# A change to a kernel

A Trainium2 kernel in raw Bass. Each change is traced through the code before it is run; then its result is given, and at the end why.

## The inputs

The reference program's inputs, by name, type and shape:

~~~text
L0_attn_a_x: float32 [16, 256, 128]
L0_attn_a_Wq: float32 [128, 128]
L0_attn_a_bq: float32 [128]
L0_attn_a_Wk: float32 [128, 128]
L0_attn_a_bk: float32 [128]
L0_attn_a_Wv: float32 [128, 128]
L0_attn_a_bv: float32 [128]
L0_attn_b_w_tor: float32 [128, 128]
L0_attn_b_b_tor: float32 [128]
L0_attn_b_in_proj_w: float32 [384, 128]
L0_attn_b_in_proj_b: float32 [384]
L0_attn_b_out_w: float32 [128, 128]
L0_attn_b_out_b: float32 [128]
L0_ffn_Wr: float32 [128, 8]
L0_ffn_Wg: float32 [8, 128, 512]
L0_ffn_Wu: float32 [8, 128, 512]
L0_ffn_Wd: float32 [8, 512, 128]
~~~

## The kernel

This version passes the check below. Parts that the changes do not touch are left out, as marked.

~~~python
from contextlib import ExitStack
import numpy as np
import concourse.bass as bass
from concourse import mybir
F32 = mybir.dt.float32
F32R = mybir.dt.float32r
BF16 = mybir.dt.bfloat16
I32 = mybir.dt.int32
U32 = mybir.dt.uint32
ALU = mybir.AluOpType
ACT = mybir.ActivationFunctionType
X = mybir.AxisListType.X
P = 128
ROWS, POSITIONS, D = 16, 256, 128
TOKENS = ROWS * POSITIONS
TILES = TOKENS // P
HEADS, HD = 16, 8
SCALE = 1.0 / float(np.sqrt(np.float32(HD)))
EPS = 1e-5
BATCH = 4
TB = BATCH * P
QUADS = TILES // BATCH
PAIRS = TILES // 2
EXPERTS, HIDDEN, TOPK = 8, 512, 2
CHUNKS = HIDDEN // P
DEPTH_SCALE = float(1.0 / np.sqrt(12))
REGION = TOKENS + P
STEPS = 71
# ... lines 29 to 36 stand in the diff
    p = np.arange(P)
    c[:, C_IDENT:C_UPPER] = np.eye(P)
    c[:, C_UPPER:C_BIAS] = p[:, None] < p[None, :]
    key = np.arange(32)
    same = (p[:, None] // 16) % 2 == key[None, :] // 16
    turn = (key[None, :] % 16 - p[:, None] % 16) % 16
    near = (turn == 0).astype(np.float32) + (turn == 1) + (turn == 15)
    c[:, C_BIAS:C_EYE] = np.where(same, near, np.float32(-1e30))
    c[:, C_EYE:C_EXPERT] = p[:, None] % 32 == key[None, :]
    c[:, C_EXPERT:C_BASE] = np.arange(EXPERTS)
# ... lines 47 to 55 stand in the diff
        self.sem, self.per = sem, per
    def start(self, eng):
        eng.sem_inc(self.sem, 2 * self.per)
    def wait(self, eng, n, part=None):
        eng.wait_ge(self.sem, n * self.per + (2 * self.per + (self.per if part is None else part)))
    def before(self, eng, n, back):
        eng.wait_ge(self.sem, n * self.per + (3 - back) * self.per)
def settle(k, eng):
    eng.sem_inc(k.idle, 1)
def emptied(eng, sem, n, s, per):
    if s >= 2:
        eng.wait_ge(sem, (n - s % 2) * (per // 2))
# ... lines 68 to 78 left out
def allocate(nc, ctx):
    k = Kernel()
    k.nc = nc
    def sb(name, shape, dt=F32):
        return ctx.enter_context(nc.sbuf_tensor(name, shape, dt))
    k.idle = ctx.enter_context(nc.semaphore("idle"))
    k.used = []
    k.clearing = set()
    def sem(name):
        num = next(n for n in nc.free_semaphores if n not in k.clearing)
        k.used.append(nc.alloc_semaphore(name, num=num))
        return k.used[-1]
    k.sem = sem
    k.wide = [ctx.enter_context(nc.psum_tensor(f"wide{i}", [P, 1024], F32)) for i in range(4)]
    k.bank = [k.wide[i // 2][:, i % 2 * 512:(i % 2 + 1) * 512] for i in range(8)]
    k.stream = sb("stream", [P, TILES, ROW])
    k.const = sb("const", [P, C_END])
    k.ident = k.const[:, C_IDENT:C_UPPER]
    k.upper = sb("upper", [P, P], BF16)
# ... lines 98 to 104 stand in the diff
    k.region = sb("region", [P, EXPERTS], BF16)
    k.wv = [sb("wv_a", [P, D]), sb("wv_b", [P, D])]
    k.wout = sb("wout", [P, D])
    k.wr = sb("wr", [P, EXPERTS])
    k.cols = sb("cols", [P, 4])
    k.rows = sb("rows", [P, D])
# ... lines 111 to 115 left out
def setup(k, d):
    nc = k.nc
    weighed, loaded, staged, folded, bias_there, bias_spread, bias_folded, cleared, evened, summed, parted = (
        k.sem(f"setup_{x}") for x in (
# ... lines 120 to 122 left out
    with ExitStack() as ctx:
        sb = lambda name, shape: ctx.enter_context(nc.sbuf_tensor(f"setup_{name}", shape, F32))
        raw = sb("raw", [P, 6, D])
        cols = sb("cols", [P, 6])
# ... lines 127 to 131 left out
        part = ctx.enter_context(nc.sbuf_tensor("setup_part", [P, 3, D], BF16))
        rest = sb("rest", [P, 2, D])
        spare = sb("spare", [P, SPARE, ROW])
        block = ctx.enter_context(nc.Block(no_gpsimd_drain=True))
# ... lines 136 to 141 left out
        def _(sp):
            for dst, src in first:
                sp.dma_start(dst, src).then_inc(weighed, 16)
            for dst, src in fixed:
                sp.dma_start(dst, src).then_inc(loaded, 16)
            sp.wait_ge(staged, 2)
            for j in range(SPARE):
                sp.dma_start(d.routed[EXPERTS * REGION + j * P:EXPERTS * REGION + (j + 1) * P, :],
                             spare[:, j, :]).then_inc(cleared, 16)
            sp.wait_ge(loaded, 16 * len(fixed))
            sp.wait_ge(cleared, 16 * SPARE)
        @block.tensor
        def _(pe):
            pe.wait_ge(weighed, 16 * len(first))
            nc.tensor.matmul(psF[:, 0:3 * D], raw[:, TORUS, :], raw[:, Q:V + 1, :], start=True, stop=True)
            for j, w in enumerate((Q, K, V)):
                last = nc.tensor.matmul(psB[:, j:j + 1], raw[:, w, :], cols[:, TORUS:TORUS + 1], start=True, stop=True)
            last.then_inc(folded, 1)
            pe.wait_ge(evened, 1)
            nc.tensor.matmul(psE[:, 0:EXPERTS], even[:, :], wr[:, :], start=True, stop=True).then_inc(summed, 1)
            pe.wait_ge(bias_spread, 1)
            nc.tensor.matmul(psB[:, P:2 * P], spread[:, :], k.wout[:, :], start=True, stop=True).then_inc(bias_folded, 1)
        @block.vector
        def _(dve):
# ... lines 166 to 171 left out
                last = nc.vector.memset(empty[:, :, D + 2:ROW], 0.0)
            last.then_inc(staged, 1)
            nc.vector.memset(k.offset[:, :], 0.0)
            dve.wait_ge(weighed, 16 * len(first))
# ... lines 176 to 187 stand in the diff
            nc.vector.tensor_tensor(bias[:, :], psB[:, 2:3], cols[:, V:V + 1], ALU.add).then_inc(bias_there, 1)
            nc.vector.tensor_tensor(k.cols[:, 3:4], psB[:, 1:2], cols[:, K:K + 1], ALU.add).then_inc(bias_there, 1)
# ... lines 190 to 196 stand in the diff
                                  psF[:, 2 * D:3 * D].rearrange("p (i g e) -> p g i e", g=4, e=HD))
            dve.wait_ge(summed, 1)
            nc.vector.tensor_tensor(k.wr[:, :], wr[:, :], psE[:, 0:EXPERTS], ALU.subtract)
            dve.wait_ge(bias_folded, 1)
            nc.vector.tensor_tensor(row[:, :], row[:, :], psB[:, P:2 * P], ALU.add).then_inc(parted, 1)
# ... lines 202 to 214 left out
def crossed(ap, n, tiles):
    return ap.rearrange("(s b m t) c -> m b s (t c)", s=ROWS, b=8, t=tiles)[bass.ds(n, 1)].rearrange("m b s x -> (m b) s x")
def make_table(k, dve, r, ps):
    nc = k.nc
    links = [0]
    def then(ins):
        ins.then_inc(r.table_sem, 1)
        links[0] += 1
        dve.wait_ge(r.table_sem, links[0])
    dve.wait_ge(r.totals, 1)
    then(nc.vector.tensor_copy(r.count_i[:, :], ps[:, 0:EXPERTS]))
    then(nc.vector.tensor_scalar(r.tiles_i[:, :], r.count_i[:, :], P - 1, None, ALU.add))
    then(nc.vector.tensor_scalar(r.tiles_i[:, :], r.tiles_i[:, :], 7, None, ALU.arith_shift_right))
    then(nc.vector.tensor_copy(r.tiles_f[:, :], r.tiles_i[:, :]))
    nc.vector.tensor_scalar(r.jump[:, :], r.tiles_f[:, :], -float(P), float(REGION), ALU.mult, ALU.add)
    then(nc.vector.tensor_tensor_scan(r.upto[:, :], r.tiles_f[:, :], k.tails[:, 0, 0:EXPERTS], 0.0, ALU.add, ALU.add))
    steps = k.const[:, C_STEP:C_ROOT]
    wide = [P, STEPS, EXPERTS]
# ... lines 233 to 238 stand in the diff
    nc.vector.tensor_copy(k.table[:, 0:STEPS, 0], r.row_f[0:1, :])
    nc.vector.memset(r.capped, 0.0)
    then(nc.vector.memset(k.table[:, STEPS:, 0], 0))
    then(nc.vector.tensor_scalar(r.capped[:, BEHIND:BEHIND + STEPS], k.step_expert[0:1, :], float(EXPERTS - 1), None, ALU.min))
    nc.vector.scalar_tensor_tensor(k.table[:, :, 1], r.capped[:, 0:STEPS + BEHIND], float(EXPERTS),
                                   r.capped[:, BEHIND:STEPS + 2 * BEHIND], ALU.mult, ALU.add)
def counted(k, tag, *names):
    return [k.sem(f"{tag}_{x}") for x in names]
def first_layer(k, d):
    nc = k.nc
    tag = "la"
    BLK = 64
# ... lines 251 to 253 left out
    scored, peaked, shifted, flat, risen, mixed, mixed_copied, flipped, inverted, divided, based, summed = counted(
# ... lines 255 to 257 left out
     seen_there, ranked, spotted, placed) = counted(
        k, tag, "stat2", "moments2", "rooted2", "part_rooted2", "normed2", "turned2", "copied2", "logits", "taken", "topped",
        "indexed", "hot", "picked", "seen", "ranked", "spotted", "placed")
    (staged0, staged1, staged2, staged3, weights_high, weights_low, wd_loaded, sent, kept, tails, totals, table_sem, gap, gap_scaled, risen2, cleared,
     o_cleared, weighed) = counted(
# ... lines 263 to 266 left out
    psP, psO, psX = k.bank[4:6], k.bank[6], k.bank[7]
    EARLY = {-4: (0,), -2: (1,), -1: (2, 3), 1: (4, 5), 2: (6, 7)}
    with ExitStack() as ctx:
        sb = lambda name, shape, dt=F32: ctx.enter_context(nc.sbuf_tensor(f"{tag}_{name}", shape, dt))
        two = lambda name, shape, dt=F32: [sb(f"{name}{u}", shape, dt) for u in range(2)]
        each = lambda name, shape: [sb(f"{name}{c}", shape) for c in range(QUADS)]
        stats, mom, root_in, rstd, nmr = (each(x, s) for x, s in (
# ... lines 274 to 276 left out
        norm = sb("norm", [P, BATCH, D])
# ... lines 278 to 284 left out
        side = sb("side", [P, TB])
# ... lines 286 to 290 left out
        hot = two("hot", [P, BATCH, TOPK, EXPERTS])
        both = two("both", [P, BATCH + 1, EXPERTS], BF16)
        spot = sb("spot", [P, BATCH, TOPK, EXPERTS])
        place = sb("place", [P, TILES, TOPK], U32)
        less, rise, total = (two(x, [P, BATCH]) for x in ("less", "rise", "total"))
        stage = [sb(f"stage{u}", [P, HIDDEN]) for u in range(4)]
# ... lines 297 to 302 stand in the diff
        block = ctx.enter_context(nc.Block(no_gpsimd_drain=True))
        @block.sync
        def _(sp):
            def weight(s):
                if s >= 4:
                    sp.wait_ge(weights_low, s - 3)
                sp.dma_start(stage[s % 4][:, :], (d.wg, d.wu)[s % 2][s // 2, :, :]).then_inc(staged[s % 4], 16)
            def keep(c):
                sp.wait_ge(summed, 2 * c + 2)
                sp.dma_start(d.kept[c * TB:(c + 1) * TB, :].rearrange("(t p) c -> p t c", p=P),
                             k.stream[:, c * BATCH:(c + 1) * BATCH, 0:D]).then_inc(kept, 16)
            for s in range(4):
                weight(s)
            for p in range(2 * QUADS + 4):
                c = p // 2
                if 2 * p + 4 < 2 * EXPERTS:
                    weight(2 * p + 4)
                    weight(2 * p + 5)
                if p < EXPERTS:
                    sp.dma_start(k.wd[:, p, :, :], d.wd[p, :, :].rearrange("(j p) c -> p j c", p=P)).then_inc(wd_loaded, 16)
                if p % 2 and 0 <= c - 1 < QUADS:
                    keep(c - 1)
            sp.wait_ge(table_sem, 1)
            for e in range(0, EXPERTS, 2):
                end = sp.value_load(r.count_i[0:1, e:e + 1], min_val=0, max_val=TOKENS)
                sp.dma_start(d.routed[bass.ds(end + e * REGION, P), :], k.tails[:, e, :]).then_inc(tails, 16)
            sp.wait_ge(tails, 16 * EXPERTS)
            sp.wait_ge(kept, 16 * QUADS)
            sp.wait_ge(wd_loaded, 16 * EXPERTS)
        @block.gpsimd
        def _(pool):
            for u in range(2):
                last = nc.gpsimd.memset(stand[u][:, :, :, :, :], 0.0)
            last.then_inc(cleared, 1)
            pool.wait_ge(cleared, 1)
            def root1(c):
                pool.wait_ge(moments, c + 1)
                nc.gpsimd.tensor_scalar(root_in[c][:, 0, :], mom[c][:, :, 1], EPS, None, ALU.add)
                nc.gpsimd.tensor_scalar(root_in[c][:, 1, :], mom[c][:, :, 0], -1.0, None, ALU.mult).then_inc(part_rooted, 1)
# ... lines 342 to 345 left out
                nc.gpsimd.tensor_tensor(nmr[c][:, :], root_in[c][:, 1, :], rstd[c][:, :], ALU.mult).then_inc(rooted, 1)
            def root2(c):
                u = c % 2
                pool.wait_ge(moments2, c + 1)
                rows = k.stream[:, c * BATCH:(c + 1) * BATCH, :]
                nc.gpsimd.tensor_scalar(root_in2[u][:, 0, :], mom2[u][:, :, 1], EPS, None, ALU.add)
                nc.gpsimd.tensor_scalar(root_in2[u][:, 1, :], mom2[u][:, :, 0], -1.0, None, ALU.mult).then_inc(part_rooted2, 1)
# ... lines 353 to 356 left out
                nc.gpsimd.tensor_tensor(rows[:, :, D + 5], root_in2[u][:, 1, :], rows[:, :, D + 4], ALU.mult).then_inc(rooted2, 1)
            def bias_values(c):
                pool.wait_ge(normed, c + 1)
                tile = k.stream[:, c * BATCH:(c + 1) * BATCH, 0:D]
                nc.gpsimd.tensor_tensor(tile, tile, k.rows[:, :].unsqueeze(1).to_broadcast([P, BATCH, D]), ALU.add)\
                    .then_inc(based, 1)
# ... lines 363 to 367 left out
            def dispatch(t):
                if t % BATCH == 0:
                    pool.wait_ge(placed, t // BATCH + 1)
                for j in range(TOPK):
                    pool.indirect_dma_start(d.routed[:, :], bass.IndirectOffsetOnAxis(ap=place[:, t, j:j + 1], axis=0),
                                            k.stream[:, t, :], None).then_inc(sent, 16)
# ... lines 374 to 392 left out
            pool.wait_ge(sent, 16 * TOPK * TILES)
        @block.tensor
        def _(pe):
            pe.wait_ge(o_cleared, 1)
# ... lines 397 to 424 left out
            def turn_x2(c):
                pe.wait_ge(summed, 2 * c + 2)
# ... lines 427 to 543 left out
        def _(dve):
# ... lines 545 to 651 left out
            def weigh(c):
# ... lines 653 to 656 left out
                nc.vector.reciprocal(total[u][:, :], total[u][:, :]).then_inc(weighed, 1)
# ... lines 658 to 689 left out
        def _(act):
# ... lines 691 to 699 left out
            def out_xT(c):
# ... lines 701 to 703 left out
                nc.scalar.activation(xT[c % 2][:, :], psP[0], ACT.Copy).then_inc(copied, 1)
            def out_q(c):
# ... lines 706 to 708 left out
                nc.scalar.activation(qT[:, :], psX, ACT.Identity, bias=k.cols[:, 0:1]).then_inc(q_out, 1)
# ... lines 710 to 727 left out
            def out_x2T(c):
# ... lines 729 to 731 left out
                nc.scalar.activation(x2T[:, :], psP[0], ACT.Copy).then_inc(copied2, 1)
            def rise_up(p, gp, w):
# ... lines 734 to 736 left out
                nc.scalar.activation(probT[p % 2][gp][w][:, :], psP[w], ACT.Exp).then_inc(risen, 1)
            def out_side(p):
# ... lines 739 to 741 left out
                nc.scalar.activation(side[:, :], psO, ACT.Copy).then_inc(mixed_copied, 1)
# ... lines 743 to 748 left out
            act.wait_ge(cleared, 2)
# ... lines 750 to 779 left out
            for e in range(1, EXPERTS, 2):
                end = act.value_load(r.count_i[0:1, e:e + 1], min_val=0, max_val=TOKENS)
                act.dma_start(d.routed[bass.ds(end + e * REGION, P), :], k.tails[:, e, :]).then_inc(tails, 16)
def second_layer(k, d):
    nc = k.nc
    tag = "lb"
    BLK = 32
    (stat, moments, rooted, part_rooted, normed, turned, copied, q_ready, q_out, k_ready, k_out, v_ready, v_out) = counted(
        k, tag, "stat", "moments", "rooted", "part_rooted", "normed", "turned", "copied", "q_ready", "q_out", "k_ready",
        "k_out", "v_ready", "v_out")
# ... lines 790 to 810 stand in the diff
        stats2, mom2, root_in2 = (two(x, s) for x, s in (
            ("stats2", [P, BATCH, 6]), ("mom2", [P, BATCH, 2]), ("root_in2", [P, BATCH])))
        norm = sb("norm", [P, BATCH, D])
        xT, qT = two("xT", [P, TB]), sb("qT", [P, TB])
        x2T = sb("x2T", [P, TB])
        kz = two("kz", [P, 4, TB])
        stand = two("stand", [P, BATCH, 4, 4, 4 * (HD + 1)])
# ... lines 818 to 821 left out
        side = sb("side", [P, TB])
# ... lines 823 to 828 left out
        hot = two("hot", [P, BATCH, TOPK, EXPERTS])
        both = two("both", [P, BATCH + 1, EXPERTS], BF16)
        spot = sb("spot", [P, BATCH, TOPK, EXPERTS])
        place = sb("place", [P, TILES, TOPK], U32)
        less, rise, total = (two(x, [P, BATCH]) for x in ("less", "rise", "total"))
# ... lines 834 to 839 stand in the diff
        block = ctx.enter_context(nc.Block(no_gpsimd_drain=True))
        def probT(c, gp, w):
            if w == 0:
                return (probT00, probT10)[gp]
# ... lines 844 to 862 stand in the diff
            for u in range(2):
                last = nc.gpsimd.memset(stand[u][:, :, :, :, :], 0.0)
            last.then_inc(cleared, 1)
            pool.wait_ge(cleared, 1)
            def root1(c):
# ... lines 868 to 870 left out
                nc.gpsimd.tensor_scalar(root_in[u][:, 1, :], mom[u][:, :, 0], -1.0, None, ALU.mult).then_inc(part_rooted, 1)
# ... lines 872 to 877 left out
                nc.gpsimd.tensor_tensor(nmr[u][:, :], root_in[u][:, 1, :], rstd[u][:, :], ALU.mult).then_inc(rooted, 1)
            def root2(c):
                u = c % 2
                pool.wait_ge(moments2, c + 1)
                nc.gpsimd.tensor_tensor(k.stream[:, c * BATCH:(c + 1) * BATCH, D + 4], root_in2[u][:, :],
                                        k.const[:, C_ROOT:C_TOKEN].to_broadcast([P, BATCH]), ALU.pow).then_inc(rooted2, 1)
            def dispatch(t):
                c = t // BATCH
                if t % BATCH == 0:
                    pool.wait_ge(placed, c + 1)
# ... lines 888 to 892 left out
                for j in range(TOPK):
                    pool.indirect_dma_start(d.routed[:, :], bass.IndirectOffsetOnAxis(ap=place[:, t, j:j + 1], axis=0),
                                            k.stream[:, t, :], None).then_inc(sent, 16)
# ... lines 896 to 907 left out
            pool.wait_ge(sent, 16 * TOPK * TILES)
        @block.tensor
        def _(pe):
# ... lines 911 to 915 left out
            pe.wait_ge(o_cleared, 1)
# ... lines 917 to 945 left out
            def turn_x2(c):
                pe.wait_ge(summed, c + 1)
# ... lines 948 to 995 left out
            def turn(c, gp, w):
# ... lines 997 to 1007 left out
                elif w == 0:
                    if c >= 2:
                        pe.wait_ge(summed, c - 1)
# ... lines 1011 to 1042 left out
            def turn_back(c):
                pe.wait_ge(divided, 2 * c + 2)
                pe.wait_ge(risen, min(4 * (c + 2) + 1, 4 * QUADS))
                if c == QUADS - 1:
                    pe.wait_ge(summed, c)
                for t in range(BATCH):
                    last = nc.tensor.transpose(psP[0][:, t * P:(t + 1) * P], mix[c % 2][:, t, :], k.ident)
                last.then_inc(back, 1)
            def map_out(c):
                pe.wait_ge(back_copied, c + 1)
# ... lines 1053 to 1057 left out
                last.then_inc(mapped, 1)
# ... lines 1059 to 1103 left out
        @block.vector
        def _(dve):
            nc.vector.memset(psO, 0.0).then_inc(o_cleared, 1)
            nc.vector.memset(both[0][:, BATCH, :], 0.0)
            dve.wait_ge(cleared, 1)
            for u in range(2):
# ... lines 1110 to 1128 stand in the diff
                    dve.wait_ge(rooted, c - 1)
                for t in range(BATCH):
                    last = nc.vector.bn_aggr(mom[u][:, t, :], stats[u][:, t, :])
                last.then_inc(moments, 1)
            def measure2(c):
                u = c % 2
                dve.wait_ge(summed, c + 1)
# ... lines 1136 to 1145 left out
                nc.vector.tensor_scalar(root_in2[u][:, :], mom2[u][:, :, 1], EPS, None, ALU.add).then_inc(moments2, 1)
# ... lines 1147 to 1158 left out
            def divide(c, w):
# ... lines 1160 to 1163 left out
                nc.vector.reciprocal(inverse, out[:, :, :, HD]).then_inc(inverted, 1)
                dve.wait_ge(inverted, o + 1)
                if c >= 2:
                    dve.wait_ge(back, c - 1)
                nc.vector.tensor_tensor(mix[c % 2][:, 2 * w:2 * w + 2, :].rearrange("p t (i g e) -> p (t i) g e", g=4, e=HD),
                                        out[:, :, :, 0:HD], inverse.unsqueeze(3).to_broadcast([P, 8, 4, HD]), ALU.mult)\
                    .then_inc(divided, 1)
# ... lines 1171 to 1177 stand in the diff
                    .then_inc(taken, 1)
            def route(c):
                u = c % 2
                dve.wait_ge(taken, c + 1)
# ... lines 1182 to 1190 left out
                nc.vector.tensor_tensor(
                    hot[u][:, :, :, :], index[:, :, 0:TOPK].unsqueeze(3).to_broadcast([P, BATCH, TOPK, EXPERTS]),
                    number.unsqueeze(1).unsqueeze(1).to_broadcast([P, BATCH, TOPK, EXPERTS]), ALU.is_equal).then_inc(hot_there, 1)
# ... lines 1194 to 1197 left out
                nc.vector.tensor_tensor(both[u][:, 0:BATCH, :], hot[u][:, :, 0, :], hot[u][:, :, 1, :], ALU.add).then_inc(picked, 1)
# ... lines 1199 to 1206 left out
            def scale_gap(c):
# ... lines 1208 to 1213 left out
                nc.vector.tensor_tensor(less[u][:, :], less[u][:, :], rstd2, ALU.mult).then_inc(gap_scaled, 1)
            def spot_ranks(c):
# ... lines 1216 to 1218 left out
                nc.vector.tensor_tensor(spot[:, :, :, :], hot[u][:, :, :, :],
                                        rank.unsqueeze(2).to_broadcast([P, BATCH, TOPK, EXPERTS]), ALU.mult).then_inc(spotted, 1)
            def find_places(c):
# ... lines 1222 to 1226 left out
                with nc.allow_low_precision(reason="one term of each sum is not zero, a whole number"):
                    nc.vector.tensor_reduce(place[:, c * BATCH:(c + 1) * BATCH, :], spot[:, :, :, :], X, ALU.add)\
                        .then_inc(placed, 1)
            def weigh(c):
                u = c % 2
                dve.wait_ge(risen2, c + 1)
                nc.vector.tensor_scalar(total[u][:, :], rise[u][:, :], 1.0, None, ALU.add).then_inc(weighed, 1)
                dve.wait_ge(weighed, 3 * c + 1)
                nc.vector.reciprocal(total[u][:, :], total[u][:, :]).then_inc(weighed, 1)
# ... lines 1236 to 1238 left out
            for c in range(-5, QUADS + 4):
# ... lines 1240 to 1256 left out
                    measure1(c + 4)
                if 0 <= c - 2 < QUADS:
                    divide(c - 2, 1)
                if 0 <= c < QUADS:
# ... lines 1261 to 1268 stand in the diff
                    shift(c, 1)
                if 0 <= c - 3 < QUADS:
                    scale_gap(c - 3)
            make_table(k, dve, r, psX)
        @block.scalar
        def _(act):
            nc.scalar.activation(k.warm[:, 4:8], k.warm[:, 0:4], ACT.Exp)
            def normalise1(c):
                u = c % 2
                act.wait_ge(rooted, c + 1)
# ... lines 1279 to 1285 stand in the diff
                act.wait_ge(turned, c + 1)
                if c >= 2:
                    act.wait_ge(v_ready, c - 1)
                nc.scalar.activation(xT[c % 2][:, :], psP[0], ACT.Copy).then_inc(copied, 1)
            def out_q(c):
# ... lines 1291 to 1293 left out
                nc.scalar.activation(qT[:, :], psX, ACT.Identity, bias=k.cols[:, 2:3]).then_inc(q_out, 1)
# ... lines 1295 to 1302 left out
            def out_v(c):
# ... lines 1304 to 1306 left out
                for j in range(4):
                    rows = slice(BLK * j, BLK * (j + 1))
# ... lines 1309 to 1312 left out
            def out_x2T(c):
# ... lines 1314 to 1316 left out
                nc.scalar.activation(x2T[:, :], psP[1], ACT.Copy).then_inc(copied2, 1)
            def out_back(c):
                act.wait_ge(back, c + 1)
                if c >= 1:
                    act.wait_ge(mapped, c)
                nc.scalar.activation(mixT[:, :], psP[0], ACT.Copy).then_inc(back_copied, 1)
            def rise_up(c, gp, w):
# ... lines 1324 to 1328 left out
                nc.scalar.activation(probT(c, gp, w)[:, :], psP[w], ACT.Exp).then_inc(risen, 1)
            def out_side(c, w):
# ... lines 1331 to 1334 left out
                nc.scalar.activation(side[:, :], psO, ACT.Copy).then_inc(mixed_copied, 1)
# ... lines 1336 to 1338 left out
            act.wait_ge(cleared, 2)
# ... lines 1340 to 1366 left out
            act.wait_ge(table_sem, 1)
            for e in range(1, EXPERTS, 2):
                end = act.value_load(r.count_i[0:1, e:e + 1], min_val=0, max_val=TOKENS)
                act.dma_start(d.routed[bass.ds(end + e * REGION, P), :], k.tails[:, e, :]).then_inc(tails, 16)
# ... lines 1371 to 1376 stand in the diff
    loaded = [k.sem(f"moe_{tag}_loaded{u}") for u in range(4)]
    placed, weighed, normed = sem("placed"), sem("weighed"), sem("normed")
    stored = [k.sem(f"moe_{tag}_stored{u}") for u in range(2)]
    psG, psU = k.bank[0:2], k.bank[2:4]
    psH, psX, psY = k.bank[4], k.bank[5:7], k.bank[7]
    FIRST, PASSES = 4, (STEPS - 6) // 4
    with ExitStack() as ctx:
        sb = lambda name, shape, dt=F32: ctx.enter_context(nc.sbuf_tensor(f"moe_{tag}_{name}", shape, dt))
        rows = [sb(f"rows{u}", [P, ROW]) for u in range(4)]
        place = [sb(f"place{u}", [P, 1], U32) for u in range(4)]
        other = [sb(f"other{u}", [P, 1]) for u in range(4)]
# ... lines 1388 to 1394 left out
        block = ctx.enter_context(nc.Block(no_gpsimd_drain=True))
        @block.sync
        def _(sp):
            def step(n, s):
                row = sp.value_load(k.table[0:1, bass.ds(n, 1), 0:1].rearrange("p a c -> p (a c)"), min_val=0, max_val=REGION_ROWS - P)
                if s >= 4:
                    weighed.before(sp, n, 4)
                    settle(k, sp)
                u = s % 4
                sp.dma_start(rows[u][:, :], d.routed[bass.ds(row, P), :]).then_inc(loaded[u], 16)
            loop(sp, step, FIRST, 4, PASSES, STEPS)
        @block.gpsimd
        def _(pool):
# ... lines 1408 to 1416 stand in the diff
        @block.tensor
        def _(pe):
            for x in (turned, gated, upped, crossed, downed):
                x.start(pe)
            def turn(n, s):
# ... lines 1422 to 1424 left out
                nc.tensor.transpose(psX[u][:, 0:P], rows[s % 4][:, 0:D], k.ident).then_inc(turned.sem, 1)
            def experts_of(n):
                both = pe.value_load(k.table[0:1, bass.ds(n, 1), 1:2].rearrange("p a c -> p (a c)"),
                                     min_val=0, max_val=EXPERTS * EXPERTS - 1)
                return both % EXPERTS, both // EXPERTS
            def up(n, s, e):
# ... lines 1431 to 1433 left out
                for j, (ps, done) in enumerate(((psG, gated), (psU, upped))):
                    for i, (x, part) in enumerate(((hi, 0), (hi, 1), (lo, 0))):
                        last = nc.tensor.matmul(ps[u][:, :], x[u][:, :], w(j, part), start=i == 0, stop=i == 2)
                    last.then_inc(done.sem, 1)
            def cross(n, s):
# ... lines 1439 to 1443 left out
                last.then_inc(crossed.sem, 1)
            def down(n, s, e):
# ... lines 1446 to 1452 left out
                last.then_inc(downed.sem, 1)
# ... lines 1454 to 1473 left out
        def _(act):
            nc.scalar.activation(k.warm[:, 4:8], k.warm[:, 0:4], ACT.Silu)
            for x in (high, glowing, crossed_copied, normed):
                x.start(act)
            def normalise(n, s):
                row = rows[s % 4]
                act.wait_ge(loaded[s % 4], (n - s % 4) * 4 + 16)
                nc.scalar.activation(row[:, 0:D], row[:, 0:D], ACT.Identity, bias=row[:, D + 5:D + 6], scale=row[:, D + 4:D + 5])\
                    .then_inc(normed.sem, 1)
            def halve(n, s):
                u = s % 2
                turned.wait(act, n)
                nc.scalar.activation(hi[u][:, :], psX[u][:, 0:P], ACT.Copy).then_inc(high.sem, 1)
            normalise(0, 0)
            normalise(1, 1)
            halve(0, 0)
            halve(1, 1)
            normalise(2, 2)
            def step(n, s):
                if s < STEPS:
                    gated.wait(act, n)
                    nc.scalar.activation(glow[s % 2][:, :], psG[s % 2][:, :], ACT.Silu).then_inc(glowing.sem, 1)
                if s + 2 < STEPS:
                    halve(n + 2, s + 2)
                if s >= 1:
                    m, u = n - 1, (s - 1) % 2
                    crossed.wait(act, m)
                    nc.scalar.activation(hidT[u][:, :], psH[:, :], ACT.Copy).then_inc(crossed_copied.sem, 1)
                if s + 3 < STEPS:
                    normalise(n + 3, s + 3)
            loop(act, step, FIRST, 4, PASSES, STEPS + 1)
        @block.vector
        def _(dve):
            for x in (low, hidden, out_ready, placed, weighed):
                x.start(dve)
            def halve(n, s):
                u = s % 2
                high.wait(dve, n)
                nc.vector.tensor_tensor(lo[u][:, :], psX[u][:, 0:P], hi[u][:, :].bitcast(F32), ALU.subtract).then_inc(low.sem, 1)
            def find_places(n, s):
                v = s % 4
                turned.wait(dve, n)
                if s >= 4:
                    dve.wait_ge(stored[s % 2], (n - s % 2) * 8 - 16)
# ... lines 1518 to 1525 stand in the diff
                nc.vector.tensor_tensor(weight[v][:, :], other[v][:, :], rows[v][:, D + 2:D + 3], ALU.add).then_inc(weighed.sem, 1)
            def give(n, s):
                u = s % 2
                downed.wait(dve, n)
                emptied(dve, stored[u], n, s, 16)
                weighed.wait(dve, n)
                nc.vector.tensor_scalar(out[u][:, :], psY[:, 0:D], weight[s % 4][:, 0:1], None, ALU.mult).then_inc(out_ready.sem, 1)
            halve(0, 0)
            halve(1, 1)
            def step(n, s):
                u = s % 2
                if s < STEPS:
                    find_places(n, s)
                    upped.wait(dve, n)
                    glowing.wait(dve, n)
                    nc.vector.tensor_tensor(hid[u][:, :], psU[u][:, :], glow[u][:, :], ALU.mult).then_inc(hidden.sem, 1)
                    weigh(n, s)
                if s + 2 < STEPS:
                    halve(n + 2, s + 2)
# ... lines 1545 to 1588 stand in the diff
    k.used = []
# ... lines 1590 to 1596 stand in the diff
class Arrays:
    pass
_P = "L0_attn_a_", "L0_attn_b_", "L0_ffn_"
def kernel(**inputs):
# ... lines 1601 to 1623 left out
        arrays[f"in_{name}"] = v
        ap[name] = nc.dram_tensor(f"in_{name}", v.shape, _mybir.dt.from_np(v.dtype), kind="ExternalInput").ap()
    d.x, d.w_split, d.wout, d.wr, d.cols, d.rows = (ap[n] for n in ("x", "w_split", "wout", "wr", "cols", "rows"))
# ... lines 1627 to 1634 stand in the diff
    r = _run(nc, [arrays], core_ids=[0])
    return _np.asarray(r.results[0]["out"]).reshape(ROWS, POSITIONS, D)
~~~

## The check

Each version is built for the chip and then run in the instruction-level simulator with its race detector on. The run must end, and the outputs must be finite and agree with the reference within bounds. A version can fail by a data race, a semaphore race, a deadlock, NaN or inf, wrong values, a read of memory that it has not written, or a refusal by the build. The simulator fills memory that was never written with NaN and refuses most reads of bytes that still belong to an earlier tile. The race detector takes semaphore waits and drains, with what follows from them, as order. Queue order serves between TensorE's matmuls and transposes, except in the row-tile case below; on another engine it does not order a compute instruction's write after an earlier compute instruction's read, whatever the distance. It also counts as data races, when nothing orders them, two engines on one PSUM bank and 32-partition quadrant, reads included; two matmuls from different row tiles of one tiling mode into one bank and quadrant; and two Pool instructions in which different Q7 cores both read or both write the same 16 partitions, the cores being counted from each operand's start partition. A wait on an engine's compute instruction covers its earlier compute instructions. Most reads of SBUF or PSUM bytes last written under another tensor's name are refused, padding included.

## Change 1, to the kernel above

~~~diff
--- before.py
+++ after.py
@@ -29,8 +29,8 @@
 BEHIND = 3
 SPARE = STEPS - TOPK * TOKENS // P
 REGION_ROWS = EXPERTS * REGION + SPARE * P
-C_IDENT, C_UPPER, C_BIAS, C_EYE, C_EXPERT, C_BASE, C_STEP, C_ROOT, C_TOKEN, C_TAIL, C_HEAD, C_END = (int(x) for x in np.cumsum(
-    [0, P, P, 32, 32, EXPERTS, EXPERTS, STEPS, 1, TILES, EXPERTS + SPARE, 4]))
+C_IDENT, C_UPPER, C_BIAS, C_EYE, C_EXPERT, C_BASE, C_STEP, C_ROOT, C_TOKEN, C_OUT, C_TAIL, C_HEAD, C_AFTER, C_END = (int(x) for x in np.cumsum(
+    [0, P, P, 32, 32, EXPERTS, EXPERTS, STEPS, 1, TILES, TILES, EXPERTS + SPARE, 4, STEPS]))
 ROW = D + 6
 def constants():
     c = np.zeros((P, C_END), np.float32)
@@ -47,9 +47,11 @@
     c[:, C_BASE:C_STEP] = np.arange(EXPERTS) * REGION
     c[:, C_STEP:C_ROOT] = np.arange(STEPS)
     c[:, C_ROOT] = -0.5
-    c[:, C_TOKEN:C_TAIL] = 2 * (np.arange(TILES) * P + p[:, None])
-    c[:, C_TAIL:C_HEAD] = 2 * (TOKENS + np.arange(EXPERTS + SPARE) * P + p[:, None])
-    c[:, C_HEAD:C_END] = (p[:, None] % 32) // HD == np.arange(4)
+    c[:, C_TOKEN:C_OUT] = np.arange(TILES) * P + p[:, None]
+    c[:, C_OUT:C_TAIL] = p[:, None] % ROWS * POSITIONS + p[:, None] // ROWS * TILES + np.arange(TILES)
+    c[:, C_TAIL:C_HEAD] = TOKENS + np.arange(EXPERTS + SPARE) * P + p[:, None]
+    c[:, C_HEAD:C_AFTER] = (p[:, None] % 32) // HD == np.arange(4)
+    c[:, C_AFTER:C_END] = 16 * ((np.arange(STEPS) + 1) // 2)
     return c
 class Signal:
     def __init__(self, sem, per=1):
@@ -98,7 +100,7 @@
     k.ones = sb("ones", [P, P], BF16)
     k.tails = sb("tails", [P, EXPERTS, ROW])
     k.step_expert = sb("step_expert", [P, STEPS])
-    k.table = sb("table", [1, STEPS + BEHIND, 2], I32)
+    k.table = sb("table", [1, STEPS + BEHIND, 3], I32)
     k.wqk = [sb("wqk_a", [P, 2, D]), sb("wqk_b", [P, 2, D])]
     k.kbias = [sb("kbias_a", [P, 4]), sb("kbias_b", [P, 4])]
     k.eye, k.torus = sb("eye", [P, 32], BF16), sb("torus", [P, 32], BF16)
@@ -176,12 +178,12 @@
             nc.vector.tensor_copy(k.upper[:, :], k.const[:, C_UPPER:C_BIAS])
             nc.vector.tensor_copy(k.torus[:, :], k.const[:, C_BIAS:C_EYE])
             nc.vector.tensor_copy(k.eye[:, :], k.const[:, C_EYE:C_EXPERT])
-            nc.vector.tensor_copy(k.stream[:, :, D], k.const[:, C_TOKEN:C_TAIL])
+            nc.vector.tensor_copy(k.stream[:, :, D], k.const[:, C_TOKEN:C_OUT])
             nc.vector.tensor_copy(k.tails[:, :, D], k.const[:, C_TAIL:C_TAIL + EXPERTS])
             nc.vector.tensor_copy(spare[:, :, D], k.const[:, C_TAIL + EXPERTS:C_HEAD]).then_inc(staged, 1)
             nc.vector.tensor_scalar(k.wqk[0][:, 0, :], raw[:, 0, :], SCALE, None, ALU.mult)
             nc.vector.tensor_copy(k.wqk[0][:, 1, :], raw[:, 1, :])
-            nc.vector.tensor_scalar(k.kbias[0][:, :], k.const[:, C_HEAD:C_END], cols[:, 1:2], None, ALU.mult)
+            nc.vector.tensor_scalar(k.kbias[0][:, :], k.const[:, C_HEAD:C_AFTER], cols[:, 1:2], None, ALU.mult)
             nc.vector.tensor_scalar(k.region[:, :], k.const[:, C_BASE:C_STEP], 1.0 / P, None, ALU.mult)
             nc.vector.tensor_scalar(k.cols[:, 0:1], cols[:, 0:1], SCALE, None, ALU.mult)
             dve.wait_ge(folded, 1)
@@ -190,7 +192,7 @@
             nc.vector.tensor_scalar(k.cols[:, 2:3], psB[:, 0:1], cols[:, Q:Q + 1], SCALE, ALU.add, ALU.mult)
             dve.wait_ge(bias_there, 2)
             nc.vector.tensor_copy(spread[:, :], bias[:, :].to_broadcast([P, P])).then_inc(bias_spread, 1)
-            nc.vector.tensor_scalar(k.kbias[1][:, :], k.const[:, C_HEAD:C_END], k.cols[:, 3:4], None, ALU.mult)
+            nc.vector.tensor_scalar(k.kbias[1][:, :], k.const[:, C_HEAD:C_AFTER], k.cols[:, 3:4], None, ALU.mult)
             nc.vector.tensor_scalar(k.wqk[1][:, 0, :], psF[:, 0:D], SCALE, None, ALU.mult)
             nc.vector.tensor_copy(k.wqk[1][:, 1, :], psF[:, D:2 * D])
             nc.vector.tensor_copy(k.wv[1][:, :].rearrange("p (g i e) -> p g i e", g=4, e=HD),
@@ -233,6 +235,10 @@
     then(nc.vector.tensor_tensor(r.past[:, :, :], steps.unsqueeze(2).to_broadcast(wide),
                                  r.upto[:, :].unsqueeze(1).to_broadcast(wide), ALU.is_ge))
     then(nc.vector.tensor_reduce(k.step_expert[:, :], r.past[:, :, :], X, ALU.add))
+    nc.vector.memset(k.table[:, :, 2], 1)
+    then(nc.vector.tensor_tensor(r.other, k.step_expert[0:1, 1:STEPS], k.step_expert[0:1, 0:STEPS - 1], ALU.not_equal))
+    then(nc.vector.tensor_tensor(r.other, r.other, k.const[0:1, C_AFTER + 1:C_END], ALU.mult))
+    then(nc.vector.tensor_scalar(k.table[:, 1:STEPS, 2], r.other, 1.0, None, ALU.max))
     then(nc.vector.tensor_tensor(r.past[:, :, :], r.past[:, :, :], r.jump[:, :].unsqueeze(1).to_broadcast(wide), ALU.mult))
     then(nc.vector.tensor_reduce(r.row_f[:, :], r.past[:, :, :], X, ALU.add))
     then(nc.vector.scalar_tensor_tensor(r.row_f[:, :], steps, float(P), r.row_f[:, :], ALU.mult, ALU.add))
@@ -297,6 +303,7 @@
         r = Kernel()
         r.totals, r.table_sem = totals, table_sem
         r.row_f, r.capped = side[:, 0:STEPS], side[0:1, TB // 2:TB // 2 + STEPS + 2 * BEHIND]
+        r.other = side[0:1, P:P + STEPS - 1]
         r.count_i, r.tiles_i = sb("count_i", [P, EXPERTS], I32), sb("tiles_i", [P, EXPERTS], I32)
         r.tiles_f, r.upto, r.jump = (sb(x, [P, EXPERTS]) for x in ("tiles_f", "upto", "jump"))
         r.past = prob[0][:, 0, 0:STEPS * EXPERTS].rearrange("p (s e) -> p s e", e=EXPERTS)
@@ -790,21 +797,19 @@
     scored, peaked, shifted, flat, risen, mixed, mixed_copied, flipped, inverted, divided = counted(
         k, tag, "scored", "peaked", "shifted", "flat", "risen", "mixed", "mixed_copied", "flipped",
         "inverted", "divided")
-    back, back_copied, mapped, summed, half_joined, joined, cleared, o_cleared = counted(
-        k, tag, "back", "back_copied", "mapped", "summed", "half_joined", "joined", "cleared", "o_cleared")
+    back, back_copied, mapped, summed, cleared, o_cleared, based = counted(
+        k, tag, "back", "back_copied", "mapped", "summed", "cleared", "o_cleared", "based")
     (stat2, moments2, rooted2, aggregated2, normed2, turned2, copied2, logits, taken, topped, indexed, hot_there, picked,
      seen_there, ranked, spotted, placed, gap, risen2, weighed) = counted(
         k, tag, "stat2", "moments2", "rooted2", "aggregated2", "normed2", "turned2", "copied2", "logits", "taken", "topped",
         "indexed", "hot", "picked", "seen", "ranked", "spotted", "placed", "gap", "risen2", "weighed")
     sent, tails, totals, table_sem, gap_scaled = counted(k, tag, "sent", "tails", "totals", "table", "gap_scaled")
-    kept_loaded = counted(k, tag, *(f"kept{c}" for c in range(QUADS)))
-    outs_loaded = counted(k, tag, "outs0", "outs1")
+    loaded = counted(k, tag, *(f"loaded{c}" for c in range(QUADS)))
     psS = k.wide[0:2]
     psP, psO, psX = k.bank[4:6], k.bank[6], k.bank[7]
     with ExitStack() as ctx:
         sb = lambda name, shape, dt=F32: ctx.enter_context(nc.sbuf_tensor(f"{tag}_{name}", shape, dt))
         two = lambda name, shape, dt=F32: [sb(f"{name}{u}", shape, dt) for u in range(2)]
-        outs = two("outs", [P, BATCH, TOPK * D])
         kept = sb("kept", [P, QUADS, BATCH, D])
         stats, mom, root_in, rstd, nmr = (two(x, s) for x, s in (
             ("stats", [P, BATCH, 6]), ("mom", [P, BATCH, 2]), ("root_in", [P, 2, BATCH]), ("rstd", [P, BATCH]), ("nmr", [P, BATCH])))
@@ -834,6 +839,7 @@
         r = Kernel()
         r.totals, r.table_sem = totals, table_sem
         r.row_f, r.capped = side[:, 0:STEPS], side[0:1, TB // 2:TB // 2 + STEPS + 2 * BEHIND]
+        r.other = side[0:1, P:P + STEPS - 1]
         r.count_i, r.tiles_i = sb("count_i", [P, EXPERTS], I32), sb("tiles_i", [P, EXPERTS], I32)
         r.tiles_f, r.upto, r.jump = (sb(x, [P, EXPERTS]) for x in ("tiles_f", "upto", "jump"))
         r.past = prob[:, 0, 0:STEPS * EXPERTS].rearrange("p (s e) -> p s e", e=EXPERTS)
@@ -844,19 +850,17 @@
             return probT11 if gp else probT01[c % 2]
         @block.sync
         def _(sp):
-            def fetch_outs(c):
-                if c >= 2:
-                    sp.wait_ge(joined, c - 1)
-                sp.dma_start(outs[c % 2][:, :, :].rearrange("p t c -> p (t c)"), crossed(d.outputs, c, BATCH))\
-                    .then_inc(outs_loaded[c % 2], 16)
             for c in range(QUADS):
-                sp.dma_start(kept[:, c, :, :].rearrange("p t c -> p (t c)"), crossed(d.kept, c, BATCH))\
-                    .then_inc(kept_loaded[c], 16)
-                fetch_outs(c)
+                sp.dma_start(kept[:, c, :, :].rearrange("p t c -> p (t c)"), crossed(d.kept, c, BATCH)).then_inc(loaded[c], 16)
+            for c in range(QUADS):
+                sp.wait_ge(summed, c + 1)
+                for t in range(BATCH):
+                    sp.dma_start(crossed(d.out, c, BATCH)[:, :, t * D:(t + 1) * D], k.stream[:, c * BATCH + t, 0:D]).then_inc(based, 16)
             sp.wait_ge(table_sem, 1)
             for e in range(0, EXPERTS, 2):
                 end = sp.value_load(r.count_i[0:1, e:e + 1], min_val=0, max_val=TOKENS)
                 sp.dma_start(d.routed[bass.ds(end + e * REGION, P), :], k.tails[:, e, :]).then_inc(tails, 16)
+            sp.wait_ge(based, 16 * TILES)
             sp.wait_ge(tails, 16 * EXPERTS)
         @block.gpsimd
         def _(pool):
@@ -1110,19 +1114,13 @@
                 for j in range(4):
                     last = nc.vector.memset(stand[u][BLK * j:BLK * (j + 1), :, :, :, j * (HD + 1) + HD], 1.0)
             last.then_inc(cleared, 1)
+            nc.vector.tensor_copy(k.stream[:, :, D], k.const[:, C_OUT:C_TAIL])
             number = k.const[:, C_EXPERT:C_BASE]
-            def join(c):
-                dve.wait_ge(kept_loaded[c], 16)
-                dve.wait_ge(outs_loaded[c % 2], 16 * (c // 2 + 1))
-                tile = k.stream[:, c * BATCH:(c + 1) * BATCH, 0:D]
-                nc.vector.tensor_tensor(tile, kept[:, c, :, :], outs[c % 2][:, :, 0:D], ALU.add).then_inc(half_joined, 1)
-                dve.wait_ge(half_joined, c + 1)
-                nc.vector.tensor_tensor(tile, tile, outs[c % 2][:, :, D:2 * D], ALU.add).then_inc(joined, 1)
             def measure1(c):
                 u = c % 2
-                dve.wait_ge(joined, c + 1)
-                for t in range(BATCH):
-                    last = nc.vector.bn_stats(stats[u][:, t, :], k.stream[:, c * BATCH + t, 0:D])
+                dve.wait_ge(loaded[c], 16)
+                for t in range(BATCH):
+                    last = nc.vector.bn_stats(stats[u][:, t, :], kept[:, c, t, :])
                 last.then_inc(stat, 1)
                 dve.wait_ge(stat, c + 1)
                 if c >= 2:
@@ -1171,7 +1169,7 @@
             def add_map(c):
                 dve.wait_ge(mapped, c + 1)
                 tile = k.stream[:, c * BATCH:(c + 1) * BATCH, 0:D]
-                nc.vector.tensor_tensor(tile, psP[0].rearrange("p (t c) -> p t c", c=D), tile, ALU.add).then_inc(summed, 1)
+                nc.vector.tensor_tensor(tile, psP[0].rearrange("p (t c) -> p t c", c=D), kept[:, c, :, :], ALU.add).then_inc(summed, 1)
             def take(c):
                 dve.wait_ge(logits, c + 1)
                 nc.vector.tensor_copy(logit[:, :, :], psP[1][:, 0:BATCH * EXPERTS].rearrange("p (t e) -> p t e", e=EXPERTS))\
@@ -1261,8 +1259,6 @@
                     peak(c, 1)
                 if 0 <= c - 3 < QUADS:
                     take(c - 3)
-                if 0 <= c + 5 < QUADS:
-                    join(c + 5)
                 if 0 <= c - 3 < QUADS:
                     route(c - 3)
                 if 0 <= c < QUADS:
@@ -1279,7 +1275,7 @@
                 if c >= 1:
                     act.wait_ge(turned, c)
                 for t in range(BATCH):
-                    last = nc.scalar.activation(norm[:, t, :], k.stream[:, c * BATCH + t, 0:D], ACT.Identity,
+                    last = nc.scalar.activation(norm[:, t, :], kept[:, c, t, :], ACT.Identity,
                                                 bias=nmr[u][:, t:t + 1], scale=rstd[u][:, t:t + 1])
                 last.then_inc(normed, 1)
             def out_xT(c):
@@ -1371,6 +1367,7 @@
 def experts(k, d, layer):
     nc = k.nc
     tag = "ab"[layer]
+    total = (d.kept, d.out)[layer]
     sem = lambda name, per=1: Signal(k.sem(f"moe_{tag}_{name}"), per)
     turned, high, low, gated, upped, glowing, hidden = (sem(x) for x in ("turned", "high", "low", "gated", "upped", "glowing", "hidden"))
     crossed, crossed_copied, downed, out_ready = sem("crossed"), sem("crossed_copied"), sem("downed"), sem("out_ready")
@@ -1408,9 +1405,14 @@
             def step(n, s):
                 u = s % 2
                 out_ready.wait(pool, n)
+                if s >= 1:
+                    after = pool.value_load(k.table[0:1, bass.ds(n, 1), 2:3].rearrange("p a c -> p (a c)"),
+                                            min_val=1, max_val=16 * STEPS)
+                    pool.wait_ge(stored[1 - u], after)
                 settle(k, pool)
-                pool.indirect_dma_start(d.expert[:, :], bass.IndirectOffsetOnAxis(ap=place[s % 4][:, 0:1], axis=0),
-                                        out[u][:, :], None, bounds_check=2*TOKENS-1, oob_is_err=False).then_inc(stored[u], 16)
+                pool.indirect_dma_start(total[:, :], bass.IndirectOffsetOnAxis(ap=place[s % 4][:, 0:1], axis=0),
+                                        out[u][:, :], None, bounds_check=TOKENS - 1, oob_is_err=False,
+                                        compute_op=ALU.add).then_inc(stored[u], 16)
             loop(pool, step, FIRST, 4, PASSES, STEPS)
             for u in range(2):
                 pool.wait_ge(stored[u], 16 * ((STEPS + 1 - u) // 2))
@@ -1518,8 +1520,7 @@
                 settle(k, dve)
                 nc.vector.scalar_tensor_tensor(other[v][:, :], rows[v][:, D + 1:D + 2], k.step_expert[:, bass.ds(n, 1)],
                                                rows[v][:, D + 3:D + 4], ALU.not_equal, ALU.mult)
-                nc.vector.scalar_tensor_tensor(place[v][:, :], rows[v][:, D + 1:D + 2], k.step_expert[:, bass.ds(n, 1)],
-                                               rows[v][:, D:D + 1], ALU.not_equal, ALU.add).then_inc(placed.sem, 1)
+                nc.vector.tensor_copy(place[v][:, :], rows[v][:, D:D + 1]).then_inc(placed.sem, 1)
             def weigh(n, s):
                 v = s % 4
                 placed.wait(dve, n)
@@ -1545,44 +1546,6 @@
                 if s >= 2:
                     give(n - 2, s - 2)
             loop(dve, step, FIRST, 4, PASSES, STEPS + 2)
-def combine(k, d):
-    nc = k.nc
-    half_joined, joined = k.sem("join_half"), k.sem("join_joined")
-    loaded = [k.sem(f"join_loaded{n}") for n in range(QUADS)]
-    stored = k.sem("join_stored")
-    with ExitStack() as ctx:
-        outs = [ctx.enter_context(nc.sbuf_tensor(f"join_outs{n}", [P, BATCH, TOPK * D], F32)) for n in range(QUADS)]
-        sums = ctx.enter_context(nc.sbuf_tensor("join_sums", [P, QUADS, BATCH, D], F32))
-        block = ctx.enter_context(nc.Block(no_gpsimd_drain=True))
-        def fetch(eng, n):
-            eng.dma_start(outs[n][:, :, :], d.outputs[n * TB:(n + 1) * TB, :].rearrange("(t p) c -> p t c", p=P))\
-                .then_inc(loaded[n], 16)
-        def give(eng, n):
-            eng.wait_ge(joined, n + 1)
-            eng.dma_start(crossed(d.out, n, BATCH), sums[:, n, :, :].rearrange("p t c -> p (t c)"))\
-                .then_inc(stored, 16)
-        @block.sync
-        def _(sp):
-            for n in range(0, QUADS, 2):
-                fetch(sp, n)
-            for n in range(0, QUADS, 2):
-                give(sp, n)
-            sp.wait_ge(stored, 16 * QUADS)
-        @block.scalar
-        def _(act):
-            for n in range(1, QUADS, 2):
-                fetch(act, n)
-            for n in range(1, QUADS, 2):
-                give(act, n)
-            act.wait_ge(stored, 16 * QUADS)
-        @block.vector
-        def _(dve):
-            for n in range(QUADS):
-                dve.wait_ge(loaded[n], 16)
-                nc.vector.tensor_tensor(sums[:, n, :, :], k.stream[:, n * BATCH:(n + 1) * BATCH, 0:D], outs[n][:, :, 0:D], ALU.add)\
-                    .then_inc(half_joined, 1)
-                dve.wait_ge(half_joined, n + 1)
-                nc.vector.tensor_tensor(sums[:, n, :, :], sums[:, n, :, :], outs[n][:, :, D:2 * D], ALU.add).then_inc(joined, 1)
 def finish(k):
     k.nc.clear_and_free_semaphores(k.used)
     k.clearing = {s.num for s in k.used}
@@ -1590,7 +1553,7 @@
 def build(nc, d):
     with ExitStack() as ctx:
         k = allocate(nc, ctx)
-        stages = [(setup,), (first_layer,), (experts, 0), (second_layer,), (experts, 1), (combine,)]
+        stages = [(setup,), (first_layer,), (experts, 0), (second_layer,), (experts, 1)]
         for stage, *half in stages:
             stage(k, d, *half)
             finish(k)
@@ -1627,8 +1590,6 @@
     d.wv, d.wg, d.wu, d.wd, d.const = ap["wv"], ap["wg"], ap["wu"], ap["wd"], ap["const"]
     scratch = lambda name, shape, dt: nc.dram_tensor(name, shape, dt).ap()
     d.routed = scratch("routed", (REGION_ROWS, ROW), F32)
-    d.expert = scratch("expert_out", (2 * (TOKENS + (EXPERTS + SPARE) * P), D), F32)
-    d.outputs = d.expert[0:2 * TOKENS, :].rearrange("(t j) c -> t (j c)", j=TOPK)
     d.kept = scratch("kept", (TOKENS, D), F32)
     d.out = nc.dram_tensor("out", (TOKENS, D), _mybir.dt.float32, kind="ExternalOutput").ap()
     build(nc, d)
~~~

### Trace

1. Hunks in order.
 - Constants: C_OUT (32 columns) and C_AFTER (71 columns) are added to `k.const`. Token numbers lose the factor 2.
 - `k.table` gets a third int32 column.
 - `setup`: slice ends are renamed to C_OUT and C_AFTER.
 - `make_table`: five new DVE instructions through `r.other`, in `side[0:1, 128:198]`, in both layers.
 - `second_layer`: `outs`, `join` and their semaphores go; `loaded[c]` and `based` come. SP stores `k.stream` to `d.out`; column D gets C_OUT. `measure1`, `normalise1` and `add_map` read `kept`.
 - `experts`: Pool loads table column 2, waits on `stored[1 - u]`, and scatters with `compute_op=ALU.add` into `d.kept` or `d.out`. `place` becomes a plain copy.
 - `combine`, `d.expert` and `d.outputs` go.

2. Constant widths. The list gives C_ROOT:C_TOKEN 1, C_TOKEN:C_OUT 32, C_OUT:C_TAIL 32, C_TAIL:C_HEAD 8+7, C_HEAD:C_AFTER 4 and C_AFTER:C_END 71. There are 14 names and 14 cumulative entries. `kbias` has 4 columns and reads C_HEAD:C_AFTER, 4 wide. Root2 still reads the one column C_ROOT:C_TOKEN. These agree.

3. Is layer 0's index the row of `d.kept`? `keep(c)` stores stream tile t, partition p to row t*128+p. C_TOKEN is `np.arange(TILES) * P + p`, the same number. All 8 stores are awaited by `sp.wait_ge(kept, 16 * QUADS)` before the experts block.

4. Is layer 1's index the row of `d.out`? `crossed` splits a row as s*256 + b*32 + m*4 + t, and partition order is b*16+s. C_OUT is p%16*256 + p//16*32 + tile. For p=17, tile 5: 256+32+5=293. In `crossed`, s=1, b=1, m=1, t=1 gives 256+32+4+1=293. Slice `t * D:(t + 1) * D` selects the same t. Source [128,128] against destination [8,16,128] has equal counts in equal order.

5. Is `d.out` complete before the adds? SP waits `summed, c + 1`, then issues four DMAs, 32 in all with 128 rows each, 4096 rows. The end waits `based` at 16*32=512. Printed code writes stream columns 0:D in this block only in `add_map`, ahead of `summed`. The added reads therefore have the final bytes, and the accumulate reads written DRAM.

6. Column D in layer 1: the DVE copy stands before the main loop. Dispatch reads `k.stream[:, t, :]` after `placed`, a later DVE increment, which covers earlier DVE instructions. The setup token numbers are replaced before any second dispatch.

7. Removed waits. `measure1(c)` writes `stats[u]`, read by `bn_aggr` of c-2. `joined` used to order this. Does a race open? For c=2: `measure1(1)` issues `bn_stats(1)` after `bn_aggr(0)` and then waits `stat, 2`. That wait covers `bn_aggr(0)`, and `bn_stats(2)` follows it. The same holds at c=7 with `stat, 7`. The write after read stays ordered.

8. The other join waits stood between `take` and `route` for c from -5 to 2. At c from 3 to 7 no join ran in the passing code, while take and route ran with their own waits (`taken, c + 1`). No printed DVE pair needs the lost wait. The left-out DVE lines cannot be checked individually.

9. `kept` readers: DVE waits `loaded[c], 16` with one semaphore per load. ACT waits `rooted`, which follows Pool's `moments` wait and so the load. `add_map(c)` runs after `measure1(c)` on DVE, which already waited. It has one PSUM and one SBUF input, within the PSUM page's limit of one PSUM tensor input for VectorE.

10. `make_table`. `r.other` takes columns 128..197 of `side`; `row_f` takes 0..70 and `capped` takes 256..332: disjoint. It now touches `side` earlier than `row_f` did. Does that meet a live reader? The intervening waits are all on `table_sem`, incremented by DVE itself, so the ordering against PE and ACT came from `r.totals` in both versions. Each new dependent instruction goes through `then`. Operand widths: step_expert 1:71 and 0:70, const C_AFTER+1:C_END, table 1:71, all 70 on partition 0. The memset of column 2 is covered by the later `then` waits before the overwrite. Step 0 keeps 1 and is not loaded.

11. Accumulate order. Two steps of one expert name different tokens, since a token's two experts differ. Steps of different experts may name the same token, so these need order. At a boundary n, `after` = 16*((n+1)//2) on the other parity. For n=9, even steps 0..8 are 5, giving 80=16*5. For n=10, odd steps 1..9 are 5, giving 80. For n=70, odd steps are 35, giving 560. This is the full count of that parity.

12. Same parity: `give` runs `emptied(dve, stored[u], n, s, 16)`. For n=10 that is 80, steps 0..8. For n=9 it is 64, steps 1..7. `out_ready` passes this to Pool. At the boundary all earlier scatters have landed, so the read-modify-write hazard in the Trainium skill's DMA page (an accumulate beside another access of the same bytes) is met by full completion counts. Later steps of that expert sit behind the same Pool wait.

13. Empty experts: step_expert can jump by two; `not_equal` still yields 1. Steps past the total have step_expert 8 and spare rows, whose tokens are at least 4096. `bounds_check=TOKENS - 1` drops them. Tail rows likewise start at 4096. No duplicate in-bounds index within a scatter remains.

14. Off a boundary the wait is `stored[1 - u] >= 1`. At n=1 only DMA 0 can meet it; at n=2 only DMA 1. At n=3, `stored[0]` is already 16 through give(2). No data depends on it, so a partial count is harmless. Could the detector object to a value below 16? Different DMAs cannot compete for it: DMA 2 is issued only after DMA 0 completed. Objection to parts of one DMA is not shown; a small risk stays.

15. Deadlock? Every count on `stored` that Pool waits for belongs to a DMA Pool has already issued. Final waits 16*36 and 16*35 match 71 steps. `after` is at most 560, inside `max_val=16 * STEPS`. SP's waits for `summed` precede tails, and no other printed instruction waits on `based`.

16. Legality: accumulate on a Pool DMA is the SWDGE feature named in the DMA page. Source and destination are fp32, so nothing is cast. The copy of fp32 to a U32 `place` is an ordinary DVE conversion of whole numbers. `place[v]` reuse at n=4 waits 32-16=16, step 0's completion, as required.

17. Space: the constants and table grow by 412+296=708 bytes per partition. `second_layer` loses 16 KiB of `outs`. The first layer's total cannot be formed, as many allocations are left out.

18. Weighing: the riskiest access is the cross-expert accumulate, closed by `pool.wait_ge(stored[1 - u], after)` together with `emptied` in `give`. Residual doubts are the wait at 1, builder limits and unseen first-layer space. The forecast is a pass.

Verdict before the run: it passes the check (chance of passing: 80 in 100).

### Result

The version failed with a semaphore race.

~~~text
SemaphoreRace: Pool (I-3882) waits for semaphore $179 moe_a_stored0 >= 1, which can be met part-way through Pool (I-3870) (incremented it to 16): on hardware the wait may pass before all of it has landed.
~~~

## Trying a fix

The message says that Pool's wait `moe_a_stored0 >= 1` can pass part-way through the earlier Pool DMA that raises the semaphore to 16. That is step 1: `u` is 1, so `stored[1 - u]` is `stored[0]`, and scatter 0 is its only source. Off an expert boundary, `not_equal` gives 0 and `tensor_scalar(..., 1.0, None, ALU.max)` makes `after` 1. Change 1 added that floor and the matching memset. Step 2 repeats the slip on `stored[1]`. The repair can supply a whole count that has been reached or will be. The floor 16 is scatter 0 or 1 complete, and no boundary value lies below it. Zero would count no increment. The floor serves both layers, so the table is the place.

~~~diff
--- before.py
+++ after.py
@@ -236,8 +236,8 @@
                                  r.upto[:, :].unsqueeze(1).to_broadcast(wide), ALU.is_ge))
     then(nc.vector.tensor_reduce(k.step_expert[:, :], r.past[:, :, :], X, ALU.add))
-    nc.vector.memset(k.table[:, :, 2], 1)
+    nc.vector.memset(k.table[:, :, 2], 16)
     then(nc.vector.tensor_tensor(r.other, k.step_expert[0:1, 1:STEPS], k.step_expert[0:1, 0:STEPS - 1], ALU.not_equal))
     then(nc.vector.tensor_tensor(r.other, r.other, k.const[0:1, C_AFTER + 1:C_END], ALU.mult))
-    then(nc.vector.tensor_scalar(k.table[:, 1:STEPS, 2], r.other, 1.0, None, ALU.max))
+    then(nc.vector.tensor_scalar(k.table[:, 1:STEPS, 2], r.other, 16.0, None, ALU.max))
     then(nc.vector.tensor_tensor(r.past[:, :, :], r.past[:, :, :], r.jump[:, :].unsqueeze(1).to_broadcast(wide), ALU.mult))
     then(nc.vector.tensor_reduce(r.row_f[:, :], r.past[:, :, :], X, ALU.add))
@@ -1408,5 +1408,5 @@
                 if s >= 1:
                     after = pool.value_load(k.table[0:1, bass.ds(n, 1), 2:3].rearrange("p a c -> p (a c)"),
-                                            min_val=1, max_val=16 * STEPS)
+                                            min_val=16, max_val=16 * STEPS)
                     pool.wait_ge(stored[1 - u], after)
                 settle(k, pool)
~~~

Steps 1 and 2 now wait for all of scatters 0 and 1. From step 3 the count 16 is already reached, and later increments on that semaphore follow it through `emptied` and `out_ready`. Boundary counts stay, and every awaited scatter is already issued, so neither deadlock nor extra space arises. The remaining risk is a fault hidden behind the first message, in the accumulates or in the second layer with its removed join waits. A pass is likelier than not. Chance of passing: 77 in 100.

The patched version passed the check.

The run bears out the cause and shows no second fault in either layer; the patched version was not run on a chip. The floor of 16 adds more order than the data needs. Off a boundary, step 1 now waits for all of scatter 0 and step 2 for all of scatter 1, though their in-range tokens differ, so those overlaps are given up. The accumulate and the boundary waits stay.

## Why change 1 failed

The deciding rule is in the Trainium skill's DMA page: one DMA raises its semaphore in up to 16 separate increments, and only the full 16 means that its data has landed. Before the change Pool had no cross-parity wait and needed none, since each token and choice had its own row of `d.expert`.

The partial wait guarded nothing. The placeholder arises only between steps of equal `step_expert`, whose in-range tokens, if any, differ, and boundaries waited for full counts. By the code a chip would likely get right sums (not run).

The trace in hindsight. Step 14 went wrong. It found the wait `stored[1 - u] >= 1`, saw that only DMA 0 can meet it at n=1, and closed with "a partial count is harmless" and "Objection to parts of one DMA is not shown". It ruled out competition between two DMAs and left a wait met part-way through one DMA as a small risk. The printed `1.0, None, ALU.max` beside `.then_inc(stored[u], 16)` shows a threshold inside one DMA's increment, and the DMA page asks for waits in multiples of 16. Its reasoning about the data was sound, but the check judges the wait.

Step 11 tested only boundary values, where counts are full. Step 1 counts five new DVE instructions in `make_table`, but the diff adds four. Step 17 gives `outs` 16 KiB per partition, but two tensors of 4*256 fp32 values are 8 KiB. Neither slip in counting bears on the failure.

To carry over. When a wait threshold on a DMA semaphore comes from a table, compute its placeholder entries as well. Check that no entry can be met part-way through a DMA, even where no data depends on that wait. A nonzero multiple of 16 is not enough by itself: each increment that the wait does not count must also be ordered after the wait or after the increments that it counts.
